# A change to a kernel

A Trainium2 kernel in raw Bass. Each change is traced through the code before it is run; then its result is given, and at the end why.

## The inputs

From the reference program:

~~~python
kernel_name = 'mk_decoder_preln_d1_seqx_r2_029c3d'
~~~

The reference program's inputs, by name, type and shape:

~~~text
x: float32 [4, 1024, 512]
ctx_1024: float32 [4, 1024, 512]
L0_attn_Wqkv: float32 [512, 1536]
L0_attn_bqkv: float32 [1536]
L0_attn_Wout: float32 [512, 512]
L0_attn_bout: float32 [512]
L0_xattn_wq: float32 [512, 512]
L0_xattn_bq: float32 [512]
L0_xattn_wk: float32 [512, 512]
L0_xattn_bk: float32 [512]
L0_xattn_wv: float32 [512, 512]
L0_xattn_bv: float32 [512]
L0_xattn_wo: float32 [512, 512]
L0_xattn_bo: float32 [512]
L0_xattn_pos_bias: float32 [1024, 1024]
L0_xattn_gamma: float32 [512]
L0_xattn_beta: float32 [512]
L0_xattn_w1: float32 [512, 2048]
L0_xattn_b1: float32 [2048]
L0_xattn_w2: float32 [2048, 512]
L0_xattn_b2: float32 [512]
L0_ffn_w1: float32 [2048, 512]
L0_ffn_conv_w: float32 [2048, 1, 3]
L0_ffn_conv_b: float32 [2048]
L0_ffn_w2: float32 [512, 2048]
~~~

## The kernel

This version passes the check below. Parts that the changes do not touch are left out, as marked.

~~~python
import math
from contextlib import ExitStack
import concourse.bass as bass
from concourse import mybir
F32 = mybir.dt.float32
F32R = mybir.dt.float32r
BF16 = mybir.dt.bfloat16
I32 = mybir.dt.int32
ALU = mybir.AluOpType
ACT = mybir.ActivationFunctionType
AX = mybir.AxisListType
P = 128
B, T, D = 4, 1024, 512
HEADS, DH = 16, 32
HID = 2048
N = B * T
KB = D // P
TB = T // P
HALF = 512
HT = HALF // P
EPS = 1e-5
RSQRT_SEED = float(0x5F3759DF)
def memory(nc, ctx, stage):
    def sb(name, shape, dt=F32):
        return ctx.enter_context(nc.sbuf_tensor(f"{stage}_{name}", shape, dt))
    def ps(name, shape, dt=F32):
        return ctx.enter_context(nc.psum_tensor(f"{stage}_{name}", shape, dt))
# ... lines 28 to 32 left out
    def sem(name):
        semaphores.append(nc.alloc_semaphore(f"{stage}_{name}"))
        return semaphores[-1]
    return sb, ps, sem
def past(engine, sem, value):
    if not (isinstance(value, int) and value <= 0):
        engine.wait_ge(sem, value)
def half_of(rows, n):
    return rows.rearrange("(n t p) d -> n p t d", p=P, t=HT)[bass.ds(n, 1)].rearrange("a p t d -> p (a t) d")
def tile_of(rows, i):
    return rows.rearrange("(n p) d -> n p d", p=P)[bass.ds(i, 1)].rearrange("a p d -> p (a d)")
# ... lines 44 to 67 left out
def project_qkv(nc, x, Wqkv, bqkv, ffn_w1, ffn_w2, qk_parts, v_rows, w1T_parts, w2T_parts, w_mean):
# ... lines 69 to 72 left out
    ACC, RING = 4, 4
# ... lines 74 to 76 left out
    FLOOR = 1e-5
# ... lines 78 to 80 left out
        sb, ps, sem = memory(nc, ctx, "qkv")
# ... lines 82 to 87 left out
        ones = sb("ones", [P, P])
        ident16 = sb("ident16", [P, P], BF16)
        round_up = sb("round_up", [P, 1])
# ... lines 91 to 96 left out
        ident = sb("ident", [P, P])
# ... lines 98 to 109 left out
        turned = ps("turned", [P, 2, HALF])
        acc = ps("acc", [P, ACC, HALF])
# ... lines 112 to 236 left out
                def turn(n, h):
                    pe.wait_ge(norm_ready, (n + 1) * HT)
                    for c in range(KB):
                        pe.wait_ge(xlo_ready, n * KB + c + 1)
                        for t in range(HT):
                            last = pe.transpose(turned[:, c % 2, t * P:(t + 1) * P],
                                                normed[:, h, t, c * P:(c + 1) * P], ident[:, :])
                        last.then_inc(turned_ready, 1)
# ... lines 245 to 431 left out
def attend(nc, qk_parts, v_rows, o_parts):
    GH = P // DH
    QG = 2 * P
    JT = QG // P
    G = T // QG
    NG = HEADS // GH
    SLOPE = 2.0 ** -(2.0 ** -(math.log2(HEADS) - 3))
    PER_GROUP = GH * JT
    UNITS = G * PER_GROUP
# ... lines 441 to 443 left out
    HB = TB // 2
    BIG = 3.0e38
    with ExitStack() as ctx:
        sb, ps, sem = memory(nc, ctx, "attend")
# ... lines 448 to 450 left out
        ident = sb("ident", [P, P])
# ... lines 452 to 466 left out
        turned = ps("turned", [P, 2, HB, P])
        out_acc = ps("out_acc", [P, 2 * QG])
# ... lines 469 to 488 left out
        out_ready = sem("out_ready")
# ... lines 490 to 509 left out
        with nc.Block() as block:
# ... lines 511 to 559 left out
                def body(turn):
                    tables(turn)
                    for qg in range(G):
                        if exists(turn, qg, 2):
                            low_part(turn, qg)
# ... lines 565 to 622 left out
                def body(turn):
                    for i in range(UNITS):
                        if not (final(turn) and i + 2 >= UNITS):
                            score(*shifted(turn, i, 2))
                        turn_probs(turn, i)
                        before(turn, i)
# ... lines 629 to 645 left out
                def copy(turn, i, x):
                    qg, h, j = split(i)
                    act.wait_ge(turned_ready[x], turn * UNITS + i + 1)
                    if i % PER_GROUP == 0 and exists(turn, qg, 2):
                        act.wait_ge(pv_step, (turn * G + qg - 1) * TB)
                    act.copy(probsT[:, qg % 2, x * HB:(x + 1) * HB, h, j * P:(j + 1) * P], turned[:, x]).then_inc(copied[x], 1)
# ... lines 652 to 675 left out
                def body(turn):
                    for i in range(UNITS):
                        exp(turn, i)
                        if not (isinstance(turn, int) and turn == 0 and i == 0):
                            t, k = shifted(turn, i, -1)
                            copy(t, k, 0)
                            if k % 4 == 3:
                                copy(t, k, 1)
                        before(turn, i)
# ... lines 685 to 693 left out
            def _(dve):
# ... lines 695 to 707 left out
                def copy(turn, i):
                    qg, h, j = split(i)
                    dve.wait_ge(turned_ready[1], turn * UNITS + i + 1)
                    if i % PER_GROUP == 0 and exists(turn, qg, 2):
                        dve.wait_ge(pv_step, (turn * G + qg - 1) * TB)
                    dve.tensor_copy(probsT[:, qg % 2, HB:TB, h, j * P:(j + 1) * P], turned[:, 1]).then_inc(copied[1], 1)
                def before(turn, i):
# ... lines 715 to 731 left out
                def body(turn):
                    for i in range(UNITS):
                        if not (final(turn) and i + 1 >= UNITS):
                            maximum(*shifted(turn, i, 1))
                        if not (isinstance(turn, int) and turn == 0 and i == 0):
                            t, k = shifted(turn, i, -1)
                            if k % 4 != 3:
                                copy(t, k)
                        before(turn, i)
# ... lines 741 to 745 left out
def mix_in(nc, x, ctx_rows, o_parts, Wout, bout, wq, bq, wk, bk, wv, bv, bo, x1_rows, emb_rows, expq_rows, ek_cols, ekv_cols, sum_cols, pos_bias, ewT_parts, e0_rows):
# ... lines 747 to 752 left out
    with ExitStack() as ctx:
        sb, ps, sem = memory(nc, ctx, "mix_in")
        NAMES = ("out", "k", "v", "q")
# ... lines 756 to 763 left out
        ident = sb("ident", [P, P])
# ... lines 765 to 792 left out
        turned = ps("turned", [P, 2, HALF])
        acc = ps("acc", [P, HT, HALF])
# ... lines 795 to 801 left out
        out_ready, k_ready, v_ready, q_ready = (sem(f"{m}_ready") for m in NAMES)
# ... lines 803 to 840 left out
        with nc.Block() as block:
            @block.sync
            def _(sp):
# ... lines 844 to 853 left out
                def store(n):
                    sp.wait_ge(norm_ready, (n + 1) * HT)
                    sp.dma_start(half_of(x1_rows, n), x1[:, :, :]).then_inc(x1_stored, 16)
                    for t in range(HT):
                        sp.wait_ge(bo_added, n * HT + t + 1)
                        sp.dma_start(tile_of(emb_rows, n * HT + t), emb_bo[:, t % 2]).then_inc(emb_stored[t % 2], 16)
# ... lines 860 to 980 left out
                def turn(n, h):
                    pe.wait_ge(emb_ready, (n + 1) * HT)
                    for c in range(KB):
                        pe.wait_ge(elo_ready, n * KB + c + 1)
                        for t in range(HT):
                            last = pe.transpose(turned[:, c % 2, t * P:(t + 1) * P], emb[:, t, c * P:(c + 1) * P], ident[:, :])
                        last.then_inc(turned_ready, 1)
# ... lines 988 to 1027 left out
            def _(act):
# ... lines 1029 to 1038 left out
                def step(n, h, more, b):
                    for tile, bias, ready, read, stored in ((kT, bias_k, k_ready, k_read, ek_stored),
# ... lines 1041 to 1045 left out
                        for f in range(KB):
                            act.wait_ge(ready, n * KB + f + 1)
                            act.activation(tile[:, f, h * HALF:(h + 1) * HALF], acc[:, f], ACT.Identity,
                                           bias=bias[:, f:f + 1]).then_inc(read, 1)
# ... lines 1050 to 1156 left out
def mix_out(nc, ewT_parts, e0_rows, wo, gamma, beta, emb_rows, expq_rows, ek_cols, ekv_cols, sum_cols, a_rows):
# ... lines 1158 to 1160 left out
    CR = 4
    KINDS = ("den", "num", "out")
    ACC, LAG = 4, 2
    AHEAD = 2
    STEPS = 2 * HT + RSQRT_STEPS
    with ExitStack() as ctx:
        sb, ps, sem = memory(nc, ctx, "mix_out")
# ... lines 1168 to 1173 left out
        ident = sb("ident", [P, P])
# ... lines 1175 to 1196 left out
        turned = ps("turned", [P, 2, HALF])
        acc = ps("acc", [P, ACC, D])
# ... lines 1199 to 1224 left out
        stored = [sem(f"stored{i}") for i in range(2)]
        def adjacent(t):
            return [c for c in (t - 1, t, t + 1) if 0 <= c < TB]
        def sequences(engine, body):
            body(0, True, True)
            with engine.Fori(1, B - 1) as b:
                body(b, False, True)
            body(B - 1, False, False)
# ... lines 1233 to 1239 left out
        with nc.Block() as block:
# ... lines 1241 to 1261 left out
                def body(b, first, more):
                    for s in range(TB):
                        if s + CR < TB:
                            load_block(b, s + CR)
                        elif more:
                            load_block(b + 1, s + CR - TB)
                        if more and s == 2:
                            load_sums(b + 1)
                        load_rows(b, s)
# ... lines 1271 to 1340 left out
            def _(pe):
# ... lines 1342 to 1382 left out
                def free_bank(b, s, kind):
                    at = len(KINDS) * s + KINDS.index(kind)
                    back = at - ACC
                    if back // len(KINDS) >= TB and KINDS[back % len(KINDS)] != "out":
                        back -= ACC
                    before, step = KINDS[back % len(KINDS)], back // len(KINDS)
# ... lines 1389 to 1517 left out
                def body(b, first, more):
                    for s in range(TB):
                        if not (first and s < LAG):
                            split_y(b, s - LAG)
                        if first and s == 1:
                            dve.wait_ge(w_hi_ready, 1)
                            dve.tensor_tensor(w_lo[:, :, :], w_raw, w_hi[:, :, :].bitcast(F32), ALU.subtract).then_inc(w_lo_ready, 1)
                        divide(b, s)
                        if more and s == TB - 1:
                            split_sums(b + 1)
                        if not (first and s <= LAG):
                            residual(b, s - LAG - 1)
# ... lines 1530 to 1536 left out
def cross_ffn(nc, w1, b1, w2, b2, gamma, beta, a_rows, x1_rows, w_mean, x2_rows, xq_parts, x_units):
    STEPS = 2 * HT + RSQRT_STEPS
    NH = 2 * B
    HB = HID // P
    LAG = 2
    RING = 2
    CHUNKS = HB // 4
    W = HID // CHUNKS
    ROUND = 1.5 * 2.0 ** 23
    LIMIT, FLOOR = 127.0, 1e-5
# ... lines 1547 to 1549 left out
    with ExitStack() as ctx:
        sb, ps, sem = memory(nc, ctx, "cross_ffn")
# ... lines 1552 to 1559 left out
        ident = sb("ident", [P, P])
# ... lines 1561 to 1574 left out
        ident16 = sb("ident16", [P, P], BF16)
# ... lines 1576 to 1584 left out
        xqT = sb("xqT", [P, 2, D], BF16)
        turned = ps("turned", [P, 2, HALF])
        h_acc = ps("h_acc", [P, 2, HALF])
        out_acc = ps("out_acc", [P, HT, D])
# ... lines 1589 to 1597 left out
        h_ready = sem("h_ready")
# ... lines 1599 to 1601 left out
        out_ready, out_read = sem("out_ready"), sem("out_read")
# ... lines 1603 to 1605 left out
        stored = sem("stored")
# ... lines 1607 to 1623 left out
        def chunk(k):
            cols, blocks = slice(k * W, (k + 1) * W), slice(k * (HB // CHUNKS), (k + 1) * (HB // CHUNKS))
            return (w1_hi[:, :, cols], w1_lo[:, :, cols], w1_raw[:, :, :]), (w2_hi[:, blocks], w2_lo[:, blocks], w2_raw[:, :, :])
        with nc.Block() as block:
            @block.sync
            def _(sp):
# ... lines 1630 to 1640 left out
                def store(n):
                    sp.wait_ge(x2_ready, (n + 1) * HT)
                    sp.dma_start(half_of(x2_rows, n), z[:, :, :]).then_inc(stored, 16)
# ... lines 1644 to 1688 left out
            def _(pe):
                pe.wait_ge(ident_step, 2)
                def turn(n, h, b, blocks):
                    pe.wait_ge(a_loaded[h], (b + 1) * 16)
                    past(pe, xqT_ready, (n - 1) * HT)
                    for c in blocks:
                        pe.wait_ge(alo_ready, n * KB + c + 1)
                        for t in range(HT):
                            last = pe.transpose(turned[:, c % 2, t * P:(t + 1) * P], a_in[:, h, t, c * P:(c + 1) * P], ident[:, :])
                        last.then_inc(turned_ready, 1)
# ... lines 1699 to 1710 left out
                def w2_product(n, j):
# ... lines 1712 to 1725 left out
                def turn_x(n, t):
# ... lines 1727 to 1729 left out
                    bank = turned[:, t % 2].bitcast(BF16)
# ... lines 1731 to 1733 left out
                def step(n, h, more, b):
                    for j in range(HB + LAG):
# ... lines 1736 to 1741 left out
                        if j >= LAG:
                            w2_product(n, j - LAG)
# ... lines 1744 to 1749 left out
            def _(act):
                def round_w(k):
                    for i, (hi, _, raw) in enumerate(chunk(k)):
                        act.wait_ge(w_loaded[i], (k + 1) * 16)
                        act.copy(hi, raw).then_inc(w_hi_ready, 1)
                def round_a(n):
                    for c in range(KB):
                        act.wait_ge(turned_ready, n * KB + c + 1)
                        if c == 0:
                            past(act, h_ready, n * HB)
                        act.copy(aT_hi[:, c], turned[:, c % 2]).then_inc(ahi_ready, 1)
                def ring_free(n, j):
                    if j == RING - 1:
                        past(act, out_ready, n * HT)
# ... lines 1764 to 1767 left out
                def copy_x(n, t):
# ... lines 1769 to 1771 left out
                    act.copy(xqT[:, t % 2], turned[:, t % 2].bitcast(BF16)[:, 0:D]).then_inc(xqT_ready, 1)
                def step(n, h, more, b):
                    for j in range(HB):
# ... lines 1775 to 1777 left out
                        act.wait_ge(h_ready, i + 1)
                        past(act, hlo_ready, i - 1)
                        act.activation(hidden[:, j % 2], h_acc[:, j % 2], ACT.Relu, bias=b1_cols[:, j:j + 1]).then_inc(relu_done, 1)
                        act.wait_ge(relu_done, i + 1)
                        ring_free(n, j)
                        act.copy(h_hi[:, j % RING], hidden[:, j % 2]).then_inc(hhi_ready, 1)
# ... lines 1784 to 1794 left out
            def _(dve):
# ... lines 1796 to 1801 left out
                def split_a(n):
                    for c in range(KB):
                        dve.wait_ge(ahi_ready, n * KB + c + 1)
                        dve.tensor_tensor(aT_lo[:, c], turned[:, c % 2], aT_hi[:, c].bitcast(F32), ALU.subtract).then_inc(alo_ready, 1)
                def residual(n, h):
                    past(dve, stored, n * 16)
                    for t in range(HT):
                        i = n * HT + t
                        dve.wait_ge(a_biased, i + 1)
                        dve.wait_ge(out_ready, i + 1)
                        dve.tensor_tensor(z[:, t], out_acc[:, t], a_in[:, h, t], ALU.add).then_inc(out_read, 1)
                def norm(n):
# ... lines 1814 to 1823 left out
                    for t in range(HT):
                        dve.scalar_tensor_tensor(out=z[:, t], in0=z[:, t], scalar=moments[:, t, 0:1], in1=gamma_row[:, :],
                                                 op0=ALU.subtract, op1=ALU.mult).then_inc(scaled, 1)
                    for t in range(HT):
# ... lines 1828 to 1830 left out
                        dve.scalar_tensor_tensor(out=z[:, t], in0=z[:, t], scalar=rstd[:, t:t + 1], in1=x1_in[:, t],
                                                 op0=ALU.mult, op1=ALU.add).then_inc(x2_ready, 1)
# ... lines 1833 to 1843 left out
                def quantise_x(n, t):
# ... lines 1845 to 1847 left out
                    dve.tensor_scalar(xn[:, :], z[:, t], x_moments[:, t, 0:1], x_rstd[:, t:t1], ALU.subtract, ALU.mult).then_inc(x_step, 1)
                    dve.wait_ge(x_step, s0 + 1)
                    dve.tensor_reduce(x_max[:, t:t1], xn[:, :], AX.X, ALU.max, apply_absolute_value=True).then_inc(x_step, 1)
                    dve.wait_ge(x_step, s0 + 2)
                    dve.tensor_scalar(x_max[:, t:t1], x_max[:, t:t1], FLOOR, None, ALU.max).then_inc(x_step, 1)
                    dve.wait_ge(x_step, s0 + 3)
                    dve.reciprocal(x_inverse[:, t:t1], x_max[:, t:t1]).then_inc(x_step, 1)
                    past(dve, unit_stored, n * 16)
                    dve.tensor_scalar(x_unit[:, t:t1], x_max[:, t:t1], w_mean[:, 0:1], 1.0 / LIMIT, ALU.mult, ALU.mult).then_inc(unit_ready, 1)
                    dve.wait_ge(x_step, s0 + 4)
                    dve.tensor_scalar(x_scale[:, t:t1], x_inverse[:, t:t1], LIMIT, None, ALU.mult).then_inc(x_step, 1)
                    dve.wait_ge(x_step, s0 + 5)
                    dve.tensor_scalar(xn[:, :], xn[:, :], x_scale[:, t:t1], ROUND, ALU.mult, ALU.add).then_inc(x_step, 1)
                    dve.wait_ge(x_step, s0 + 6)
                    past(dve, xq_turned, i - 1)
                    dve.tensor_scalar(xq[:, t % 2], xn[:, :], -ROUND, None, ALU.add).then_inc(xq_ready, 1)
# ... lines 1864 to 1872 left out
                        dve.tensor_tensor(h_lo[:, j % RING], hidden[:, j % 2], h_hi[:, j % RING].bitcast(F32), ALU.subtract)\
                            .then_inc(hlo_ready, 1)
                        if isinstance(n, int) and n == 0 and j % (HB // CHUNKS) == 0 and j // (HB // CHUNKS) + 1 < CHUNKS:
                            split_w(j // (HB // CHUNKS) + 1)
                        if j == 2 and not (isinstance(n, int) and n == 0):
                            norm(n - 1)
                    if more:
                        split_a(n + 1)
                    residual(n, h)
                split_a(0)
                split_w(0)
                steps(dve, step)
                norm(NH - 1)
                x_factors(NH - 1)
                for t in range(HT):
                    quantise_x(NH - 1, t)
def quantised_ffn(nc, w1T_parts, conv_w, conv_b, w2T_parts, w_mean, x2_rows, xq_parts, x_units, out_rows):
# ... lines 1890 to 1915 stand in the diff
        h_scale = sb("h_scale", [P, 2])
        h_unit = sb("h_unit", [P, 4])
        h_rounded = sb("h_rounded", [P, 4, D])
        hq = sb("hq", [P, 2, HID], BF16)
# ... lines 1920 to 1927 stand in the diff
        const_step = sem("const_step")
# ... lines 1929 to 1935 stand in the diff
        silu_done = sem("silu_done")
        h_turned, h_maxed, h_step = sem("h_turned"), sem("h_maxed"), sem("h_step")
        h_rounded_up, hq_ready = sem("h_rounded_up"), sem("hq_ready")
        hq_turned, hqT_ready = sem("hq_turned"), sem("hqT_ready")
# ... lines 1940 to 2181 stand in the diff
        return nc.dram_tensor(name, shape, dt, kind="Internal").ap()
    def rows(tensor):
        return tensor.rearrange("b t d -> (b t) d")
    qk_parts = dram("qk_parts", [2, B, KB, P, 2, T])
    v_rows = dram("v_rows", [B, KB, T, P])
    o_parts = dram("o_parts", [B, KB, P, 2, T])
    x1_rows, emb_rows, expq_rows = (dram(name, [N, D]) for name in ("x1_rows", "emb_rows", "expq_rows"))
    ek_cols, ekv_cols = dram("ek_cols", [B, KB, P, T]), dram("ekv_cols", [B, KB, P, T])
    sum_cols = dram("sum_cols", [B, 2, KB, P, TB])
    a_rows, x2_rows = dram("a_rows", [N, D]), dram("x2_rows", [N, D])
    ewT_parts, e0_rows = dram("ewT_parts", [TB, P, 2, 3 * P]), dram("e0_rows", [96, T])
    xq_parts, x_units = dram("xq_parts", [N // P, P, D], BF16), dram("x_units", [N])
    w1T_parts, w2T_parts = dram("w1T_parts", [KB, P, HID], BF16), dram("w2T_parts", [HID // P, P, D], BF16)
    with ExitStack() as ctx:
        w_mean = ctx.enter_context(nc.sbuf_tensor("w_mean", [P, 2], F32))[:, :]
        project_qkv(nc, x, attn_Wqkv, attn_bqkv, w1, w2, qk_parts, v_rows, w1T_parts, w2T_parts, w_mean)
        attend(nc, qk_parts, v_rows, o_parts)
        mix_in(nc, rows(x), rows(ctx_1024), o_parts, attn_Wout, attn_bout, wq, bq, wk, bk, wv, bv, bo,
               x1_rows, emb_rows, expq_rows, ek_cols, ekv_cols, sum_cols, pos_bias, ewT_parts, e0_rows)
        mix_out(nc, ewT_parts, e0_rows, wo, gamma, beta, emb_rows, expq_rows, ek_cols, ekv_cols, sum_cols, a_rows)
        cross_ffn(nc, xw1, xb1, xw2, xb2, gamma, beta, a_rows, x1_rows, w_mean, x2_rows, xq_parts, x_units)
        quantised_ffn(nc, w1T_parts, conv_w, conv_b, w2T_parts, w_mean, x2_rows, xq_parts, x_units, rows(out))
# ... lines 2204 to 2208 left out
def kernel(**inputs):
# ... lines 2210 to 2217 left out
    out = nc.dram_tensor("out", [B, T, D], F32, kind="ExternalOutput").ap()
# ... lines 2219 to 2221 left out
~~~

## The check

Each version is built for the chip and then run in the instruction-level simulator with its race detector on. The run must end, and the outputs must be finite and agree with the reference within bounds. A version can fail by a data race, a semaphore race, a deadlock, NaN or inf, wrong values, a read of memory that it has not written, or a refusal by the build. The simulator fills memory that was never written with NaN and refuses most reads of bytes that still belong to an earlier tile.

## Change 1, to the kernel above

~~~diff
--- before.py
+++ after.py
@@ -1890,26 +1890,28 @@
     HB = HID // P
     ROUND = 1.5 * 2.0 ** 23
     LIMIT, FLOOR = 127.0, 1e-5
-    GW = 2 * D
     CR = 3
     SHARE = 4
+    UNITS = 2 * B
+    TILES = N // P
+    H_STEPS = 5
     with ExitStack() as ctx:
         sb, ps, sem = memory(nc, ctx, "quantised_ffn")
         w1T = sb("w1T", [P, KB, HID], BF16)
         w2T = sb("w2T", [P, HB, D], BF16)
-        h = sb("h", [P, HB, T])
+        h = sb("h", [P, 2, HB, HALF])
         ident = sb("ident", [P, P])
         ident16 = sb("ident16", [P, P], BF16)
-        ones = sb("ones", [P, P])
         round_up = sb("round_up", [P, 1])
         round_down = sb("round_down", [P, 1])
         taps = sb("taps", [P, HB, 3])
         conv_bias = sb("conv_bias", [P, HB])
         xqT = sb("xqT", [P, 2, TB, D], BF16)
         unit_row = sb("unit_row", [P, 2, T])
-        y = sb("y", [P, 2, T + 2])
-        conv = sb("conv", [P, CR, T])
-        right_tap = sb("right_tap", [P, 2, T])
+        edges = sb("edges", [P, HB, 2])
+        y = sb("y", [P, 2, 2, HALF + 2])
+        conv = sb("conv", [P, CR, HALF])
+        right_tap = sb("right_tap", [P, 2, HALF])
         bank_max = sb("bank_max", [P, 2, 4])
         h_max = sb("h_max", [P, 2])
         h_inverse = sb("h_inverse", [P, 2])
@@ -1920,8 +1922,9 @@
         hqT = sb("hqT", [P, 2, HID], BF16)
         x2_in = sb("x2_in", [P, 4, D])
         out = sb("out", [P, 2, D])
+        acc = ps("acc", [P, 2, HALF])
         big = ps("big", [P, 4, D])
-        turned = ps("turned", [P, 2, GW], BF16)
+        turned = ps("turned", [P, 2, D], BF16)
         out_acc = ps("out_acc", [P, D])
         w_loaded = [sem(f"w_loaded{i}") for i in range(2)]
         small_loaded = sem("small_loaded")
@@ -1929,7 +1932,8 @@
         ident_step = sem("ident_step")
         xq_loaded = [sem(f"xq_loaded{i}") for i in range(2)]
         unit_loaded = [sem(f"unit_loaded{i}") for i in range(2)]
-        h_ready, y_ready = sem("h_ready"), sem("y_ready")
+        edges_ready, edges_done = sem("edges_ready"), sem("edges_done")
+        h_ready, y_edged, y_ready = sem("h_ready"), sem("y_edged"), sem("y_ready")
         centre_ready = {"act": sem("centre_by_act"), "dve": sem("centre_by_dve")}
         right_ready = sem("right_ready")
         left_added, right_added = sem("left_added"), sem("right_added")
@@ -1940,242 +1944,286 @@
         out_ready, out_done = sem("out_ready"), sem("out_done")
         x2_loaded = [sem(f"x2_loaded{i}") for i in range(4)]
         stored = [sem(f"stored{i}") for i in range(2)]
-        H_STEPS = 5
-        def sequences(engine, body):
-            body(0, True)
-            for b in range(1, B - 1):
-                body(b, True)
-            body(B - 1, False)
         def by_dve(f):
             return f % SHARE == SHARE - 1
-        def wait_centre(engine, b, f):
-            if f < 0:
-                b, f = b - 1, f + HB
-            if by_dve(f):
-                past(engine, centre_ready["dve"], b * (HB // SHARE) + f // SHARE + 1)
-            else:
-                past(engine, centre_ready["act"], b * (HB - HB // SHARE) + f - f // SHARE + 1)
+        def wait_centre(engine, i):
+            past(engine, centre_ready["dve"], (i + 1) // SHARE)
+            past(engine, centre_ready["act"], i + 1 - (i + 1) // SHARE)
+        def slots(work, turn):
+            for u in range(UNITS + 1):
+                for f in range(HB):
+                    if u < UNITS:
+                        work(u, f)
+                    turn(u, f)
+            for f in range(4):
+                turn(UNITS + 1, f)
+        def tile_at(u, f, back):
+            j = (u - 1) * HT + f // 4 - back
+            return j if 0 <= j < TILES else None
         with nc.Block() as block:
             @block.sync
             def _(sp):
                 def load_x(b):
-                    past(sp, h_ready, (b - 1) * HB * 2)
+                    past(sp, h_ready, 2 * (b - 1) * HB)
+                    past(sp, edges_ready, b - 1)
                     sp.dma_start(xqT[:, b % 2], xq_parts[b * TB:(b + 1) * TB].rearrange("t p n -> p t n")).then_inc(xq_loaded[b % 2], 16)
-                    past(sp, y_ready, (b - 1) * HB * 2)
+                    past(sp, y_ready, 2 * (b - 1) * HB)
+                    past(sp, edges_done, b - 1)
                     sp.dma_start(unit_row[:, b % 2], row(x_units, b * T, T)).then_inc(unit_loaded[b % 2], 16)
-                def store(i, t):
-                    sp.wait_ge(out_done, i + 1)
-                    sp.dma_start(tile_of(out_rows, i), out[:, t % 2]).then_inc(stored[t % 2], 16)
+                def work(u, f):
+                    if f == 2 and u % 2 == 0 and 0 < u < UNITS - 2:
+                        load_x(u // 2 + 1)
+                def turn(u, f):
+                    if f % 4 == 0:
+                        j = tile_at(u, f, 0)
+                        if j is not None:
+                            past(sp, out_done, j - 3)
+                            sp.dma_start(x2_in[:, j % 4], tile_of(x2_rows, j)).then_inc(x2_loaded[j % 4], 16)
+                    if f % 4 == 1:
+                        j = tile_at(u, f, 2)
+                        if j is not None:
+                            store(j)
+                def store(j):
+                    sp.wait_ge(out_done, j + 1)
+                    sp.dma_start(tile_of(out_rows, j), out[:, j % 2]).then_inc(stored[j % 2], 16)
                 load_x(0)
                 sp.dma_start(w1T[:, :, :], w1T_parts.rearrange("k p n -> p k n")).then_inc(w_loaded[0], 16)
+                load_x(1)
                 sp.dma_start(w2T[:, :, :], w2T_parts.rearrange("f p n -> p f n")).then_inc(w_loaded[1], 16)
-                def body(b, more):
-                    if more:
-                        load_x(b + 1)
-                    for t in range(TB):
-                        i = b * TB + t
-                        past(sp, out_done, i - 3)
-                        sp.dma_start(x2_in[:, t % 4], tile_of(x2_rows, i)).then_inc(x2_loaded[t % 4], 16)
-                        if t:
-                            store(i - 1, t - 1)
-                    store(b * TB + TB - 1, TB - 1)
-                sequences(sp, body)
+                slots(work, turn)
                 for i in range(2):
-                    sp.wait_ge(stored[i], B * TB // 2 * 16)
+                    sp.wait_ge(stored[i], TILES // 2 * 16)
             @block.gpsimd
             def _(pool):
                 with nc.allow_non_contiguous_dma(reason="small convolution weights"):
                     pool.dma_start(taps[:, :, :], conv_w.rearrange("(c p) a k -> p c (a k)", p=P)).then_inc(small_loaded, 16)
                     pool.dma_start(conv_bias[:, :], columns(conv_b, 0, HID)).then_inc(small_loaded, 16)
-                pool.memset(ones[:, :], 1.0).then_inc(const_step, 1)
                 pool.memset(round_up[:, :], ROUND).then_inc(const_step, 1)
                 pool.memset(round_down[:, :], -ROUND).then_inc(const_step, 1)
-                pool.memset(y[:, :, 0:1], 0.0).then_inc(const_step, 1)
-                pool.memset(y[:, :, T + 1:T + 2], 0.0).then_inc(const_step, 1)
+                for s in range(2):
+                    pool.memset(y[:, 0, s, 0:1], 0.0).then_inc(const_step, 1)
+                    pool.memset(y[:, 1, s, HALF + 1:], 0.0).then_inc(const_step, 1)
                 identity(pool, ident[:, :], ident_step)
                 pool.wait_ge(ident_step, 2)
                 pool.tensor_copy(ident16[:, :], ident[:, :]).then_inc(ident_step, 1)
                 pool.wait_ge(small_loaded, 32)
-                pool.wait_ge(const_step, 5)
+                pool.wait_ge(const_step, 6)
                 pool.sem_inc(const_step, 1)
-                def round_h(i, t):
-                    for g in range(4):
-                        pool.wait_ge(h_rounded_up, i * 4 + g + 1)
+                def work(u, f):
+                    i = u * HB + f
+                    pool.wait_ge(right_ready, i + 1)
+                    pool.wait_ge(left_added, i + 1)
+                    pool.tensor_tensor(conv[:, i % CR], conv[:, i % CR], right_tap[:, i % 2], ALU.add).then_inc(right_added, 1)
+                def round_h(j, groups):
+                    for g in groups:
+                        pool.wait_ge(h_rounded_up, j * 4 + g + 1)
                         if g == 0:
-                            past(pool, hq_turned, 2 * (i - 1))
-                        pool.tensor_tensor(hq[:, t % 2, g * D:(g + 1) * D], h_rounded[:, g], round_down[:, :].to_broadcast([P, D]),
+                            past(pool, hq_turned, 4 * (j - 1))
+                        pool.tensor_tensor(hq[:, j % 2, g * D:(g + 1) * D], h_rounded[:, g], round_down[:, :].to_broadcast([P, D]),
                                            ALU.add).then_inc(hq_ready, 1)
-                def body(b, more):
-                    for f in range(HB):
-                        i = b * HB + f
-                        pool.wait_ge(right_ready, i + 1)
-                        pool.wait_ge(left_added, i + 1)
-                        pool.tensor_tensor(conv[:, f % CR], conv[:, f % CR], right_tap[:, f % 2], ALU.add).then_inc(right_added, 1)
-                    for t in range(TB):
-                        round_h(b * TB + t, t)
-                sequences(pool, body)
+                def turn(u, f):
+                    j = tile_at(u, f, 1)
+                    if j is not None and f % 4 in (0, 1):
+                        round_h(j, range(2 * (f % 4), 2 * (f % 4) + 2))
+                slots(work, turn)
             @block.tensor
             def _(pe):
-                pe.wait_ge(const_step, 6)
+                pe.wait_ge(const_step, 7)
                 pe.wait_ge(ident_step, 3)
-                def turn_h(i, t, b):
-                    for g in range(4):
+                def edge_products(b):
+                    pe.wait_ge(xq_loaded[b % 2], (b // 2 + 1) * 16)
+                    past(pe, y_ready, 2 * b * HB - 1)
+                    rows = xqT[:, b % 2, HT - 1:HT + 1, :]
+                    for f in range(HB):
+                        for k, col in ((0, P - 1), (1, 0)):
+                            for c in range(KB):
+                                last = pe.matmul(acc[:, 0, 2 * f + k:2 * f + k + 1], w1T[:, c, f * P:(f + 1) * P],
+                                                 xqT[:, b % 2, HT - 1 + k, c * P + col:c * P + col + 1], start=c == 0, stop=c == KB - 1)
+                    last.then_inc(edges_ready, 1)
+                def work(u, f):
+                    i, b, s = u * HB + f, u // 2, u % 2
+                    if f == 0 and s == 0:
+                        pe.wait_ge(edges_done, b + 1)
+                    past(pe, y_ready, i - 1)
+                    for c in range(KB):
+                        last = pe.matmul(acc[:, i % 2], w1T[:, c, f * P:(f + 1) * P], xqT[:, b % 2, s * HT:(s + 1) * HT, c * P:(c + 1) * P],
+                                         start=c == 0, stop=c == KB - 1)
+                    last.then_inc(h_ready, 1)
+                def turn_h(j, groups):
+                    u, t = j // HT, j % HT
+                    for g in groups:
                         if t == 0:
-                            pe.wait_ge(y_ready, (b + 1) * HB * 2)
-                            pe.wait_ge(silu_done, b * HB + 4 * (g + 1))
-                        else:
-                            pe.wait_ge(h_rounded_up, (i - 1) * 4 + g + 1)
+                            pe.wait_ge(silu_done, u * HB + 4 * (g + 1))
+                        past(pe, h_rounded_up, (j - 1) * 4 + g + 1)
                         for k in range(4):
-                            last = pe.transpose(big[:, g, k * P:(k + 1) * P], h[:, g * 4 + k, t * P:(t + 1) * P], ident[:, :])
+                            last = pe.transpose(big[:, g, k * P:(k + 1) * P], h[:, u % 2, g * 4 + k, t * P:(t + 1) * P], ident[:, :])
                         last.then_inc(h_turned, 1)
-                def turn_hq(i, t):
-                    for s in range(2):
-                        pe.wait_ge(hq_ready, i * 4 + 2 * (s + 1))
-                        past(pe, hqT_ready, (i - 1) * 2 + s + 1)
-                        for k in range(8):
-                            at = (s * 8 + k) * P
-                            last = pe.transpose(turned[:, s, k * P:(k + 1) * P], hq[:, t % 2, at:at + P], ident16[:, :])
+                def turn_hq(j, groups):
+                    for g in groups:
+                        pe.wait_ge(hq_ready, j * 4 + g + 1)
+                        past(pe, hqT_ready, j * 4 + g - 1)
+                        for k in range(4):
+                            at = (g * 4 + k) * P
+                            last = pe.transpose(turned[:, g % 2, k * P:(k + 1) * P], hq[:, j % 2, at:at + P], ident16[:, :])
                         last.then_inc(hq_turned, 1)
-                def w2_product(i, t):
-                    past(pe, out_done, i)
-                    for f in range(HB):
-                        if f % 8 == 0:
-                            pe.wait_ge(hqT_ready, i * 2 + f // 8 + 1)
-                        last = pe.matmul(out_acc[:, :], hqT[:, t % 2, f * P:(f + 1) * P], w2T[:, f], start=f == 0, stop=f == HB - 1)
-                    last.then_inc(out_ready, 1)
-                def body(b, more):
-                    pe.wait_ge(xq_loaded[b % 2], (b // 2 + 1) * 16)
-                    for f in range(HB):
-                        for s in range(2):
-                            bank = (f % 2) * 2 + s
-                            if f >= 2:
-                                pe.wait_ge(y_ready, (b * HB + f - 2) * 2 + s + 1)
-                            else:
-                                past(pe, h_rounded_up, (b - 1) * TB * 4 + (TB - 1) * 4 + bank + 1)
-                            for c in range(KB):
-                                last = pe.matmul(big[:, bank], w1T[:, c, f * P:(f + 1) * P], xqT[:, b % 2, s * HT:(s + 1) * HT, c * P:(c + 1) * P],
-                                                 start=c == 0, stop=c == KB - 1)
-                            last.then_inc(h_ready, 1)
-                    turn_h(b * TB, 0, b)
-                    for t in range(TB):
-                        i = b * TB + t
-                        if t + 1 < TB:
-                            turn_h(i + 1, t + 1, b)
-                        if t:
-                            w2_product(i - 1, t - 1)
-                        turn_hq(i, t)
-                    w2_product(b * TB + TB - 1, TB - 1)
+                def w2_product(j, blocks):
+                    if blocks[0] == 0:
+                        past(pe, out_done, j)
+                    for f in blocks:
+                        if f % 4 == 0:
+                            pe.wait_ge(hqT_ready, j * 4 + f // 4 + 1)
+                        last = pe.matmul(out_acc[:, :], hqT[:, j % 2, f * P:(f + 1) * P], w2T[:, f], start=f == 0, stop=f == HB - 1)
+                    if blocks[-1] == HB - 1:
+                        last.then_inc(out_ready, 1)
+                def turn(u, f):
+                    r = f % 4
+                    here, last, before = (tile_at(u, f, back) for back in range(3))
+                    if r == 0 and before is not None:
+                        w2_product(before, range(HB // 2, HB))
+                    if r in (1, 2):
+                        groups = range(2 * (r - 1), 2 * r)
+                        if here is not None:
+                            turn_h(here, groups)
+                        if last is not None:
+                            turn_hq(last, groups)
+                    if r == 3 and last is not None:
+                        w2_product(last, range(HB // 2))
+                    if f == HB - 1 and u % 2 == 1 and u < UNITS - 1:
+                        edge_products(u // 2 + 1)
                 pe.wait_ge(w_loaded[0], 16)
+                edge_products(0)
                 pe.wait_ge(w_loaded[1], 16)
-                sequences(pe, body)
+                slots(work, turn)
             @block.scalar
             def _(act):
-                act.wait_ge(const_step, 6)
-                def silu(b, f):
-                    i = b * HB + f
+                act.wait_ge(const_step, 7)
+                def silu(i):
                     act.wait_ge(right_added, i + 1)
+                    u, f = i // HB, i % HB
                     if f == 0:
-                        past(act, h_turned, b * TB * 4)
-                    act.activation(h[:, f], conv[:, f % CR], ACT.Silu).then_inc(silu_done, 1)
-                def round_h_up(i, t):
-                    act.wait_ge(h_step, (i + 1) * H_STEPS)
+                        past(act, h_turned, (u - 1) * HT * 4)
+                    act.activation(h[:, u % 2, f], conv[:, i % CR], ACT.Silu).then_inc(silu_done, 1)
+                def work(u, f):
+                    i, s = u * HB + f, u % 2
+                    act.wait_ge(y_ready, i + 1)
+                    if not by_dve(i):
+                        past(act, silu_done, i - CR + 1)
+                        act.activation(conv[:, i % CR], y[:, s, i % 2, 1:HALF + 1], ACT.Identity, bias=conv_bias[:, f:f + 1],
+                                       scale=taps[:, f, 1:2]).then_inc(centre_ready["act"], 1)
+                    past(act, right_added, i - 1)
+                    act.wait_ge(y_edged, i + 1)
+                    act.activation(right_tap[:, i % 2], y[:, s, i % 2, 2:HALF + 2], ACT.Identity, scale=taps[:, f, 2:3])\
+                        .then_inc(right_ready, 1)
+                    if i >= 2:
+                        silu(i - 2)
+                def round_h_up(j):
+                    act.wait_ge(h_step, (j + 1) * H_STEPS)
                     for g in range(4):
-                        past(act, hq_ready, (i - 1) * 4 + g + 1)
-                        act.activation(h_rounded[:, g], big[:, g], ACT.Identity, bias=round_up[:, :], scale=h_scale[:, t % 2:t % 2 + 1])\
+                        past(act, hq_ready, (j - 1) * 4 + g + 1)
+                        act.activation(h_rounded[:, g], big[:, g], ACT.Identity, bias=round_up[:, :], scale=h_scale[:, j % 2:j % 2 + 1])\
                             .then_inc(h_rounded_up, 1)
-                def body(b, more):
-                    for f in range(HB):
-                        i = b * HB + f
-                        act.wait_ge(y_ready, (i + 1) * 2)
-                        if not by_dve(f):
-                            past(act, silu_done, i - CR + 1)
-                            act.activation(conv[:, f % CR], y[:, f % 2, 1:T + 1], ACT.Identity, bias=conv_bias[:, f:f + 1],
-                                           scale=taps[:, f, 1:2]).then_inc(centre_ready["act"], 1)
-                        past(act, right_added, i - 1)
-                        act.activation(right_tap[:, f % 2], y[:, f % 2, 2:T + 2], ACT.Identity, scale=taps[:, f, 2:3])\
-                            .then_inc(right_ready, 1)
-                        if f >= 2:
-                            silu(b, f - 2)
-                    silu(b, HB - 2)
-                    silu(b, HB - 1)
-                    round_h_up(b * TB, 0)
-                    for t in range(TB):
-                        i = b * TB + t
-                        if t + 1 < TB:
-                            round_h_up(i + 1, t + 1)
-                        for s in range(2):
-                            act.wait_ge(hq_turned, i * 2 + s + 1)
-                            if s == 0:
-                                past(act, out_ready, i - 1)
-                            act.copy(hqT[:, t % 2, s * GW:(s + 1) * GW], turned[:, s]).then_inc(hqT_ready, 1)
-                sequences(act, body)
+                def copy_hq(j, groups):
+                    for g in groups:
+                        act.wait_ge(hq_turned, j * 4 + g + 1)
+                        if g == 0:
+                            past(act, out_ready, j - 1)
+                        act.copy(hqT[:, j % 2, g * D:(g + 1) * D], turned[:, g % 2]).then_inc(hqT_ready, 1)
+                def turn(u, f):
+                    r = f % 4
+                    if u == UNITS and f == 0:
+                        silu(UNITS * HB - 2)
+                        silu(UNITS * HB - 1)
+                    last = tile_at(u, f, 1)
+                    if r == 0 and last is not None:
+                        round_h_up(last)
+                    if r in (1, 2) and last is not None:
+                        copy_hq(last, range(2 * (r - 1), 2 * r))
+                slots(work, turn)
             @block.vector
             def _(dve):
-                def scale(step, base, largest, inverse, factor, unit, mean):
-                    dve.wait_ge(step, base)
-                    dve.tensor_scalar(largest, largest, FLOOR, None, ALU.max).then_inc(step, 1)
-                    dve.wait_ge(step, base + 1)
-                    dve.reciprocal(inverse, largest).then_inc(step, 1)
-                    dve.tensor_scalar(unit, largest, mean, 1.0 / LIMIT, ALU.mult, ALU.mult).then_inc(step, 1)
-                    dve.wait_ge(step, base + 2)
-                    dve.tensor_scalar(factor, inverse, LIMIT, None, ALU.mult).then_inc(step, 1)
-                def scale_h(i, t):
-                    s, s1, u = t % 2, t % 2 + 1, t % 4
-                    for g in range(4):
-                        dve.wait_ge(h_turned, i * 4 + g + 1)
-                        dve.tensor_reduce(bank_max[:, s, g:g + 1], big[:, g], AX.X, ALU.max, apply_absolute_value=True)\
-                            .then_inc(h_maxed, 1)
-                    dve.wait_ge(h_maxed, (i + 1) * 4)
-                    past(dve, h_rounded_up, (i - 1) * 4)
-                    past(dve, out_done, i - 3)
-                    dve.tensor_reduce(h_max[:, s:s1], bank_max[:, s], AX.X, ALU.max).then_inc(h_step, 1)
-                    scale(h_step, i * H_STEPS + 1, h_max[:, s:s1], h_inverse[:, s:s1], h_scale[:, s:s1], h_unit[:, u:u + 1], w_mean[:, 1:2])
-                def finish(b, t):
-                    i = b * TB + t
-                    dve.wait_ge(x2_loaded[t % 4], (b * 2 + t // 4 + 1) * 16)
-                    past(dve, stored[t % 2], (b * (TB // 2) + t // 2) * 16)
-                    dve.wait_ge(out_ready, i + 1)
-                    dve.scalar_tensor_tensor(out=out[:, t % 2], in0=out_acc[:, :], scalar=h_unit[:, t % 4:t % 4 + 1], in1=x2_in[:, t % 4],
-                                             op0=ALU.mult, op1=ALU.add).then_inc(out_done, 1)
-                def dequantise(b, f):
-                    i = b * HB + f
-                    wait_centre(dve, b, f - 2)
+                def find_edges(b):
+                    dve.wait_ge(edges_ready, b + 1)
+                    dve.wait_ge(unit_loaded[b % 2], (b // 2 + 1) * 16)
+                    past(dve, y_edged, 2 * b * HB)
+                    dve.tensor_tensor(edges[:, :, :], acc[:, 0, 0:2 * HB].rearrange("p (f k) -> p f k", k=2),
+                                      unit_row[:, b % 2, HALF - 1:HALF + 1].unsqueeze(1).to_broadcast([P, HB, 2]), ALU.mult)\
+                        .then_inc(edges_done, 1)
+                def dequantise(i):
+                    u, f = i // HB, i % HB
+                    b, s = u // 2, u % 2
+                    wait_centre(dve, i - 2)
                     past(dve, right_ready, i - 1)
                     past(dve, left_added, i - 1)
-                    for s in range(2):
-                        dve.wait_ge(h_ready, i * 2 + s + 1)
-                        dve.tensor_tensor(y[:, f % 2, 1 + s * HALF:1 + (s + 1) * HALF], big[:, (f % 2) * 2 + s],
-                                          unit_row[:, b % 2, s * HALF:(s + 1) * HALF], ALU.mult).then_inc(y_ready, 1)
-                def centre(b, f):
-                    i = b * HB + f
-                    dve.wait_ge(y_ready, (i + 1) * 2)
+                    dve.wait_ge(edges_done, b + 1)
+                    edge = slice(HALF + 1, HALF + 2) if s == 0 else slice(0, 1)
+                    dve.tensor_copy(y[:, s, i % 2, edge], edges[:, f, 1 - s:2 - s]).then_inc(y_edged, 1)
+                    dve.wait_ge(h_ready, i + 1)
+                    dve.tensor_tensor(y[:, s, i % 2, 1:HALF + 1], acc[:, i % 2], unit_row[:, b % 2, s * HALF:(s + 1) * HALF], ALU.mult)\
+                        .then_inc(y_ready, 1)
+                def centre(i):
+                    u, f = i // HB, i % HB
+                    dve.wait_ge(y_ready, i + 1)
                     past(dve, silu_done, i - CR + 1)
-                    dve.tensor_scalar(conv[:, f % CR], y[:, f % 2, 1:T + 1], taps[:, f, 1:2], conv_bias[:, f:f + 1], ALU.mult, ALU.add)\
-                        .then_inc(centre_ready["dve"], 1)
-                def add_left(b, f):
-                    i = b * HB + f
-                    dve.wait_ge(y_ready, (i + 1) * 2)
-                    wait_centre(dve, b, f)
-                    dve.scalar_tensor_tensor(out=conv[:, f % CR], in0=y[:, f % 2, 0:T], scalar=taps[:, f, 0:1], in1=conv[:, f % CR],
+                    dve.tensor_scalar(conv[:, i % CR], y[:, u % 2, i % 2, 1:HALF + 1], taps[:, f, 1:2], conv_bias[:, f:f + 1],
+                                      ALU.mult, ALU.add).then_inc(centre_ready["dve"], 1)
+                def add_left(i):
+                    u, f = i // HB, i % HB
+                    dve.wait_ge(y_ready, i + 1)
+                    dve.wait_ge(y_edged, i + 1)
+                    wait_centre(dve, i)
+                    dve.scalar_tensor_tensor(out=conv[:, i % CR], in0=y[:, u % 2, i % 2, 0:HALF], scalar=taps[:, f, 0:1], in1=conv[:, i % CR],
                                              op0=ALU.mult, op1=ALU.add).then_inc(left_added, 1)
-                def body(b, more):
-                    dve.wait_ge(unit_loaded[b % 2], (b // 2 + 1) * 16)
-                    for f in range(HB):
-                        dequantise(b, f)
-                        if f:
-                            add_left(b, f - 1)
-                        if by_dve(f):
-                            centre(b, f)
-                    add_left(b, HB - 1)
-                    scale_h(b * TB, 0)
-                    for t in range(TB):
-                        if t + 1 < TB:
-                            scale_h(b * TB + t + 1, t + 1)
-                        if t:
-                            finish(b, t - 1)
-                    finish(b, TB - 1)
-                dve.wait_ge(const_step, 6)
-                sequences(dve, body)
+                def find_max(j, groups):
+                    for g in groups:
+                        dve.wait_ge(h_turned, j * 4 + g + 1)
+                        if g == 0:
+                            past(dve, h_step, (j - 1) * H_STEPS)
+                        dve.tensor_reduce(bank_max[:, j % 2, g:g + 1], big[:, g], AX.X, ALU.max, apply_absolute_value=True)\
+                            .then_inc(h_maxed, 1)
+                def scale_h(j):
+                    s, s1, k = j % 2, j % 2 + 1, j % 4
+                    base = j * H_STEPS
+                    dve.wait_ge(h_maxed, (j + 1) * 4)
+                    past(dve, h_rounded_up, (j - 1) * 4)
+                    past(dve, out_done, j - 3)
+                    dve.tensor_reduce(h_max[:, s:s1], bank_max[:, s], AX.X, ALU.max).then_inc(h_step, 1)
+                    dve.wait_ge(h_step, base + 1)
+                    dve.tensor_scalar(h_max[:, s:s1], h_max[:, s:s1], FLOOR, None, ALU.max).then_inc(h_step, 1)
+                    dve.wait_ge(h_step, base + 2)
+                    dve.reciprocal(h_inverse[:, s:s1], h_max[:, s:s1]).then_inc(h_step, 1)
+                    dve.tensor_scalar(h_unit[:, k:k + 1], h_max[:, s:s1], w_mean[:, 1:2], 1.0 / LIMIT, ALU.mult, ALU.mult).then_inc(h_step, 1)
+                    dve.wait_ge(h_step, base + 4)
+                    dve.tensor_scalar(h_scale[:, s:s1], h_inverse[:, s:s1], LIMIT, None, ALU.mult).then_inc(h_step, 1)
+                def finish(j):
+                    dve.wait_ge(x2_loaded[j % 4], (j // 4 + 1) * 16)
+                    past(dve, stored[j % 2], j // 2 * 16)
+                    dve.wait_ge(out_ready, j + 1)
+                    dve.scalar_tensor_tensor(out=out[:, j % 2], in0=out_acc[:, :], scalar=h_unit[:, j % 4:j % 4 + 1], in1=x2_in[:, j % 4],
+                                             op0=ALU.mult, op1=ALU.add).then_inc(out_done, 1)
+                def work(u, f):
+                    i = u * HB + f
+                    dequantise(i)
+                    if i:
+                        add_left(i - 1)
+                    if by_dve(i):
+                        centre(i)
+                def turn(u, f):
+                    r = f % 4
+                    if u == UNITS and f == 0:
+                        add_left(UNITS * HB - 1)
+                    here, before = tile_at(u, f, 0), tile_at(u, f, 2)
+                    if r == 1 and before is not None:
+                        finish(before)
+                    if r == 2 and here is not None:
+                        find_max(here, range(0, 2))
+                    if r == 3 and here is not None:
+                        find_max(here, range(2, 4))
+                        scale_h(here)
+                    if f == HB - 1 and u % 2 == 1 and u < UNITS - 1:
+                        find_edges(u // 2 + 1)
+                dve.wait_ge(const_step, 7)
+                find_edges(0)
+                slots(work, turn)
 def decoder_layer(nc, x, ctx_1024, attn_Wqkv, attn_bqkv, attn_Wout, attn_bout, wq, bq, wk, bk, wv, bv, wo, bo, pos_bias,
                   gamma, beta, xw1, xb1, xw2, xb2, w1, conv_w, conv_b, w2, out):
     def dram(name, shape, dt=F32):
~~~

### Trace

1. Hunks in order.
 - Constants: `GW` goes; `UNITS = 2*B` = 8, `TILES = N // P` = 32 and `H_STEPS = 5` come in, with HB = 16 and HT = 4.
 - SBUF: `h` becomes two half-sequence slots, `edges` is new, `y` is indexed by half and by parity, `conv` and `right_tap` shrink to HALF, and `ones` goes.
 - PSUM: `acc` (2 banks) is new; `turned` becomes `[P, 2, D]` BF16.
 - Semaphores: `edges_ready`, `edges_done` and `y_edged` are new.
 - Helpers: `sequences` gives way to `slots(work, turn)` and `tile_at`; `wait_centre` takes a flat index.
 - All five engine streams are rewritten around `work` (first product and convolution) and `turn` (quantise, second product, output).

2. Space. PSUM: `acc` takes 2 banks, `big` 4, `turned` 2*512*2 = 2048 bytes = 1, and `out_acc` 1, so 8 of 8. SBUF: `h` stays at 64 KiB, `conv` falls from 12 to 6 KiB, `right_tap` from 8 to 4, `y` grows by 16 bytes, and `edges` adds 128 bytes. It fits.

3. Constants. The Pool engine's memsets are `round_up`, `round_down` and two for each of two values of s, so 6. The line `pool.wait_ge(const_step, 6)` followed by `sem_inc` gives the 7 on which the others wait. The count agrees. The outer columns `y[:, 0, s, 0:1]` and `y[:, 1, s, HALF + 1:]` are zeroed here. The inner ones come from `tensor_copy(y[:, s, i % 2, edge], edges[:, f, 1 - s:2 - s])`: s = 0 takes k = 1 (column 512) into index 513, and s = 1 takes k = 0 (column 511) into index 0. Both are the right neighbours.

4. Edge products in `acc[:, 0]`. Each one-column group runs all four c before the next group starts. The Trainium skill's PSUM page says that a start clears bits and not data, so finished columns survive. For b = 1 the wait is `y_ready` 31, which covers item 30, the last user of bank 0. `find_edges` reads after `edges_ready`, and the next `work` at f = 0, s = 0 waits `edges_done` b + 1. Ordered.

5. Convolution ring. For i = 0, `wait_centre(-2)` gives -1 and 0, both skipped by `past`. For i = 5, `wait_centre(3)` asks 1 of the Vector count and 3 of the ACT count, which matches items 0 to 3. `right_ready` 4 and `left_added` 4 likewise release y of item 3. Bank `acc[:, 1]` is released by `y_ready` 4 before product 5. `conv[:, i % 3]` is released by `silu_done` i - 2, meaning item i - 3. Closed by these counts.

6. Does the slot schedule block midway? For group slots r = 0 to 3 with here = j:
 - ACT at r = 0 runs `round_h_up(j-1)`, which needs `h_step` j*5 from the previous r = 3.
 - Pool at r = 0 and 1 runs `round_h(j-1)`.
 - PE at r = 1 and 2 runs `turn_h(j)` and `turn_hq(j-1)`.
 - ACT at r = 1 and 2 copies `hqT`.
 - Vector at r = 2 and 3 finds the maximum.
 The Pool engine's turn at f follows `left_added` of item i, which Vector issues in slot f + 1 before its own turn. PE supplies the product for that slot before its turn, so no cycle is closed. The `silu_done` u*16 that `turn_h` needs at f = 2 comes from ACT `work` at f = 1. `find_edges` at f = 15 waits for PE's turn at f = 15, which needs only copies from r = 1. No cycle appears in the middle.

7. `turned` now holds both slots in one 2 KiB bank. Is a PE write ordered against an ACT read of that bank? For j = 0, g = 1 the wait is `past(pe, hqT_ready, 0)`, which emits nothing, and `hq_ready` 2 comes from Pool. ACT's copy of group 0 waits `hq_turned` 1. Nothing orders the copy of `turned[:, 0]` against the transposes into `turned[:, 1]`. The PSUM page says that TensorE writes and ScalarE reads in one bank and quadrant collide even on different bytes. This is a real hazard, but the actual overlap depends on timing: group 1 must first pass through a Pool add, while the copy of group 0 starts after four transposes. It stands as a possible fault.

8. The tail of `slots`. `tile_at` gives `(u - 1) * HT + f // 4 - back`.
 - First trip: (1, 0) has here = 0; last and before are negative, so None.
 - Middle: (2, 0) has here = 4, last = 3, before = 2.
 - End of the main loop: (8, 12 to 15) has here = 7*4 + 3 = 31, last = 30, before = 29.
 - After it, `for f in range(4): turn(UNITS + 1, f)` gives u = 9, f = 0 to 3: here = 32 becomes None, last = 31, before = 30.
 For `before` to be 31, f // 4 must be 1 at u = 9, that is f = 4 to 7. Those turns are never called.

9. What is lost for tile 31?
 - PE at (9, 3) issues `w2_product(31, range(HB // 2))`, blocks 0 to 7. The second half sits under `if r == 0 and before is not None` with before = 31, which never occurs. The 32nd `out_ready` increment is never issued.
 - Vector's last `finish(before)` is at (9, 1) with before = 30, so `out_done` stops at 31.
 - Sync's last `store(j)` is at (9, 1) with `tile_at(9, 1, 2)` = 30.

10. The end of Sync's stream: `for i in range(2): sp.wait_ge(stored[i], TILES // 2 * 16)` asks 256 of each. `stored[0]` receives tiles 0, 2, ..., 30: 16 stores, 256. `stored[1]` receives tiles 1, 3, ..., 29: 15 stores, 240. No other printed line in this stage increments `stored[1]`. The second wait is never met, on any schedule. Even without it, the last 128 output rows would stay unwritten.

11. Remaining places. `load_x(2)` and `load_x(3)` are issued at u = 2 and 4 with h, edge and y waits for b - 2, and the wait (b // 2 + 1)*16 matches. `h_unit` slots are released by `out_done` j - 3. In `scale_h`, `h_step` reaches base + 4 only after both the reciprocal and the unit, which covers the factor's input. The name `rows` in `edge_products` is an unused view.

12. Weighing. The missing drain slot for tile 31 leaves Sync waiting for 256 on a semaphore that ends at 240, which is certain on every schedule. The shared `turned` bank is a possible collision that a detector could name earlier. The certain one ranks first, so the forecast is a hang.

Verdict before the run: it deadlocks (chance of passing: 3 in 100).

### Result

The version failed with a data race.

~~~text
PsumBankConflict: PSUM bank conflict (core 0): PE WRITE(quantised_ffn_turned) and the earlier Activation READ(quantised_ffn_turned) both use PSUM bank 6, partitions 0-31, and nothing orders them: the earlier instruction is Activation instruction #2249 and engine PE is only synchronized with Activation instructions through #2243.
Prior Instruction I-24421 : ACT TensorCopy wait:S[quantised_ffn_hq_turned]>=1 out=[dt.bfloat16@quantised_ffn_hqT_set:[[4096, 128], [1, 512]]] in=[dt.bfloat16@quantised_ffn_turned_set:[[1024, 128], [1, 512]]]  update:S[quantised_ffn_hqT_ready]++1
Current Instruction I-21273 :  PE Matmult wait:S[quantised_ffn_hq_ready]>=2 out=[dt.bfloat16@quantised_ffn_turned_set+512:[[1024, 128], [1, 128]]] in=[dt.bfloat16@quantised_ffn_ident16_set:[[128, 128], [1, 128]], dt.bfloat16@quantised_ffn_hq_set+512:[[4096, 128], [1, 128]]] start_tensor_calc=True stop_tensor_calc=True is_transpose=True tile_size=(128, 128) tile_position=(0, 0) 
~~~

## Trying a fix

Step 7 found it: ACT's copy after `hq_turned` 1 and PE's write at +512 after `hq_ready` 2 share bank 6, and PE has observed ACT #2243, not #2249. Each group needs the preceding copy. Steps 8 to 10 found the missing drain slots, mended too.

~~~diff
--- before.py
+++ after.py
@@ -1956,5 +1956,5 @@
                         work(u, f)
                     turn(u, f)
-            for f in range(4):
+            for f in range(6):
                 turn(UNITS + 1, f)
         def tile_at(u, f, back):
@@ -2062,5 +2062,5 @@
                     for g in groups:
                         pe.wait_ge(hq_ready, j * 4 + g + 1)
-                        past(pe, hqT_ready, j * 4 + g - 1)
+                        past(pe, hqT_ready, j * 4 + g)
                         for k in range(4):
                             at = (g * 4 + k) * P
~~~

Waiting for `hqT_ready` j*4 + g puts every earlier copy before the next write of the shared bank. ACT copies that group in the same or an earlier slot, so no cycle closes. Turns (9, 4) and (9, 5) finish and store tile 31, giving `stored[1]` its 256; all other tiles there are None. No space is added. A further hidden race or wrong value in the rewritten stage is the remaining risk. Chance of passing: 86 in 100.

The patched version passed the check.

The run confirms that the two hunks together satisfy the check, though not on a chip; neither was run alone, and the hang at the tail was never seen. The new wait cures the race: PE cannot write either half of `turned` until the previous group is copied. It gives up the overlap of PE's transposes with ACT's copy, which one shared bank cannot allow. `range(6)` is enough. No other printed place needs mending.

## Why change 1 failed

The passing kernel alternated halves in the same way, but its `GW` = 1024 BF16 columns gave each half 2048 bytes, a bank of its own; that protected it. The rule comes from the Trainium skill's PSUM page: a TensorE write and a ScalarE read in one bank and quadrant may collide even on different bytes; on a chip, an overlap raises an error status, and the read mostly returns wrong data. For the tail, the drain must reach each stage's last tile.

The trace in hindsight. Step 7 found the exact pair but closed it as "a possible fault" because the overlap "depends on timing". Step 12 then put the hang first as certain. What went unchecked is the check's own rule: a race detector objects to missing order, whether or not the accesses meet in time. The absent wait at j = 0, g = 1 was already on the page, so the report was as certain as the hang. It also comes with tile 0, while the unmet wait on `stored[1]` stands at the end of Sync's stream.

The second fault, in steps 8 to 10, is sound by recount: `for f in range(4)` stops before `before` = 31, and 15 * 16 = 240 is short of 256. That hang was not run, since the race stopped the version. The patched version lacks it: with `range(6)`, u = 9 and f = 4 or 5 give 8 * 4 + 1 - 2 = 31.

Step 6 is too narrow where it says that PE's turn at f = 15 "needs only copies from r = 1": `w2_product` also waits for `out_done`, and `edge_products` for `xq_loaded` and for `y_ready` 2 * b * HB - 1. Those come from earlier slots of Vector and from Sync's earlier load, so its conclusion that no cycle closes holds. The other counts recheck.

To carry over. When a change shrinks a double-buffered PSUM tensor so that both slots fall in one 2 KiB bank, check that the writer waits for the reader of the other slot too. Rank a missing order on such a bank as a certain report by the race detector, ahead of a hang at the kernel's end.
